# Two normalized graph convolutions with residual, then a graph attention layer

A Trainium2 kernel in raw Bass, and a series of changes to it. Each change is traced through the code, then its result is given.

The kernel normalizes `x`, projects it and stores the scaled rows in `tab1`, while node sums are held transposed in `acc`. For each of two convolutions Pool gathers table rows by edge into the ring `G`, PE multiplies them by one-hot windows `sel` into two `agg` banks, and DVE adds each window into `acc`. `LAG` iterations behind, DVE builds `diag`, PE spreads it into `pD`, DVE scales into `tmp`, ACT applies Relu into `z`, and PE projects `z`. The first convolution sends its result through `tab` to `tab2` with stores issued by SP; the second adds the residual, normalizes, and stores `xo` into `xtab` and `ltab` for the final attention. Ordering between engines is by hand-counted semaphores, and a flag `bad` selects between the windowed loop and an edge-by-edge loop.

## The inputs

The reference program's inputs, by name, type and shape:

~~~text
x: float32 [12500, 256]
src: int32 [200000]
dst: int32 [200000]
L0_gnn_W_pre: float32 [256, 256]
L0_gnn_b_pre: float32 [256]
L0_gnn_W1: float32 [256, 256]
L0_gnn_b1: float32 [256]
L0_gnn_W2: float32 [256, 256]
L0_gnn_b2: float32 [256]
L0_gnn_W_post: float32 [256, 256]
L0_gnn_b_post: float32 [256]
L1_gnn_weight: float32 [256, 256]
L1_gnn_attn_l: float32 [4, 64]
L1_gnn_attn_r: float32 [4, 64]
~~~

## The kernel

This version passes the check below. Parts that the changes do not touch are left out, as marked.

~~~python
import concourse.bass as bass
from concourse import mybir
from contextlib import ExitStack
F32 = mybir.dt.float32
BF16 = mybir.dt.bfloat16
I32 = mybir.dt.int32
ALU = mybir.AluOpType
ACT = mybir.ActivationFunctionType
AX = mybir.AxisListType
P = 128
CPG = 4
WIN = 64
HALF = 2
GPI = 2 * HALF
CPH = CPG * HALF
CPI = 2 * CPH
RING = 4
LAG = 2
FB = 7
EPS = 1e-5
SLOPE = 0.01
def ceil(a, b):
    return -(-a // b)
def build_gnn(nc, x, src, dst, W_pre, b_pre, W1, b1, W2, b2, W_post, b_post, weight, attn_l,
              attn_r, out):
    N, D = x.shape
    E = src.shape[0]
    HEADS, DH = attn_l.shape
    KH = D // P
    TILES = ceil(N, P)
    LAST = N - (TILES - 1) * P
    NP = TILES * P
    ITERS = ceil(E, CPI * P)
    CHUNKS = ITERS * CPI
    GROUPS = ITERS * GPI
    FULL = E // P
    REST = E % P
    RAW = ceil(CHUNKS, P)
    XW = D + HEADS
    BATCHES = TILES // FB
    assert TILES % (2 * FB) == 0 and ITERS == TILES and KH == 2 and HEADS * DH == D
    assert RAW * P >= CHUNKS and GROUPS <= 512 and ITERS % 2 == 0 and LAG == 2
    tab1 = nc.dram_tensor("tab1", (NP, D), F32).ap()
    tab2 = nc.dram_tensor("tab2", (NP, D), F32).ap()
    xtab = nc.dram_tensor("xtab", (NP, XW), F32).ap()
    ltab = nc.dram_tensor("ltab", (NP, HEADS), F32).ap()
    dscr = nc.dram_tensor("dscr", (TILES, P), F32).ap()
    dst_row = dst.rearrange("(a e) -> a e", a=1)
    with ExitStack() as ctx:
        def sb(name, shape, dt=F32):
            return ctx.enter_context(nc.sbuf_tensor(name, shape, dt))
        def sem(name):
            return ctx.enter_context(nc.semaphore(name))
        acc = sb("acc", [P, KH, NP])
        accf = acc[:, :, :].rearrange("p h n -> p (h n)")
        idx = sb("idx", [P, CHUNKS + CPI], I32)
        fdst = sb("fdst", [P, TILES], I32)
        rel = sb("rel", [P, CHUNKS + CPI])
        base_i = sb("base_i", [1, GROUPS], I32)
        base_bc = sb("base_bc", [P, GROUPS])
        iota = sb("iota", [P, P])
        ident = sb("ident", [P, P])
        ones = sb("ones", [P, P])
        ones_b = sb("ones_b", [P, P], BF16)
        dinv = sb("dinv", [P, TILES])
        G = sb("G", [P, RING * CPH, D])
        sel = sb("sel", [P, RING * CPH, WIN])
        selb = sel[:, 0:CPI // 2, :].bitcast(BF16).rearrange("p (j) w -> p (j w)")\
            .rearrange("p (j w) -> p j w", w=WIN)
        stage = sb("stage", [P, RING * CPH], I32)
        Wc = sb("Wc", [P, KH, D])
        W2s = sb("W2s", [P, KH, D])
        Wp = sb("Wp", [P, KH, D])
        Wx = sb("Wx", [P, KH, D + 2 * HEADS])
        bc_bc = sb("bc_bc", [P, D])
        bp_bc = sb("bp_bc", [P, D])
        b1c = sb("b1c", [P, KH])
# ... lines 78 to 82 left out
        tab = sb("tab", [P, 2, FB, D])
        diag = sb("diag", [P, P])
        tmp = sb("tmp", [P, KH, P])
        z = sb("z", [P, KH, P])
# ... lines 87 to 89 left out
        rs = sb("rs", [P, 2, 4, FB])
        drs = accf[:, 0:3 * TILES].rearrange("p (a t) -> p a t", a=3)
        degr = accf[0:TILES, 4 * TILES:4 * TILES + P]
        nrm = sb("nrm", [P, 2, 2, FB])
# ... lines 94 to 103 left out
        RW = RAW * P
# ... lines 105 to 123 left out
        agg = [ctx.enter_context(nc.psum_tensor(f"agg{i}", [P, 512], F32)) for i in range(2)]
        pD = ctx.enter_context(nc.psum_tensor("pD", [P, 512], F32))
        pA = [ctx.enter_context(nc.psum_tensor(f"pA{i}", [P, 512], F32)) for i in range(2)]
        pT = [ctx.enter_context(nc.psum_tensor(f"pT{i}", [P, 512], F32)) for i in range(2)]
        pX = ctx.enter_context(nc.psum_tensor("pX", [P, 512], F32))
# ... lines 129 to 211 left out
        def hold(eng, name, signal, value):
            eng.wait_ge(signal, value)
            eng.sem_inc(s_passed[name], 1)
        def cols(t):
            return bass.ds(t * P, P)
        def staged(c, s):
            return c * (ITERS // 2 + (s < 2)) + 1
        def iterations(eng, body):
            for r in range(2):
                body(r, r, False)
            with eng.Fori(1, ITERS // 2) as u:
                for r in range(2):
                    body(u * 2 + r, r, True, u)
        @block.sync
        def _(sp):
# ... lines 227 to 247 left out
            def load_batch(n, b, tiles):
                sp.dma_start(xin[:, b, 0:tiles, :],
                             x[bass.ds(n * (FB * P), tiles * P), :].rearrange("(t p) d -> p t d", p=P))\
                  .then_inc(p_x[b], 16)
            def store_batch(n, b):
                sp.dma_start(tab1[bass.ds(n * (FB * P), FB * P), :].rearrange("(t p) d -> p t d", p=P),
                             tab[:, b, :, :]).then_inc(p_w[b], 16)
            load_batch(0, 0, FB)
# ... lines 256 to 260 left out
            def sequence(i, loads):
                for b in range(2):
                    sp.wait_ge(p_h, i * (2 * FB) + FB * (b + 1))
                    if loads[b]:
                        load_batch(i * 2 + 2 + b, b, loads[b])
                    sp.wait_ge(p_tab, i * (2 * FB) + FB * (b + 1))
                    store_batch(i * 2 + b, b)
            SEQS = BATCHES // 2
# ... lines 269 to 273 left out
            with sp.Fori(0, TILES) as t:
                sp.wait_ge(c1_tab, t + 1)
                sp.dma_start(tab2[cols(t), :], tab[:, 0, 0, :]).then_inc(c1_w, 16)
            sp.dma_start(xin[:, 0, 0, :], x[0:P, :]).then_inc(c2_x, 16)
            def store_x(t):
                sp.wait_ge(c2_xo, t + 1)
                sp.dma_start(xtab[cols(t), :], xo[:, 0:XW]).then_inc(c2_w, 16)
                sp.dma_start(ltab[cols(t), :], xo[:, XW:XW + HEADS]).then_inc(c2_w, 16)
            with sp.Fori(0, TILES - 2) as t:
                sp.wait_ge(c2_x1, t + 1)
# ... lines 284 to 290 left out
            def store_out(b, q, tiles):
                sp.dma_start(out[bass.ds(b * FB * P, tiles * P), :].rearrange("(t p) d -> p t d", p=P),
                             ob[:, q, 0:tiles, :]).then_inc(f_out[q], 16)
            with sp.Fori(0, BATCHES // 2 - 1) as j:
# ... lines 295 to 305 left out
        def _(pool):
            pool.memset(ones[:, :], 1.0)
            pool.memset(ones_b[:, :], 1.0)
            pool.memset(ident[:, :], 0.0).then_inc(s_const, 1)
            pool.iota(iota[:, :], [[1, P]], base=0, channel_multiplier=0,
                      allow_small_or_imprecise_dtypes=True).then_inc(s_const, 1)
            pool.wait_ge(s_const, 2)
            pool.affine_select(out=ident[:, :], in_=ident[:, :], compare_op=ALU.not_equal, fill=1.0,
                               base=0, pattern=[[-1, P]], channel_multiplier=1).then_inc(s_const, 1)
            pool.iota(gchk[:, 1, :].rearrange("p (i g) -> p i g", g=GPI), [[P, ITERS], [0, GPI]],
                      base=(1 - LAG) * P, channel_multiplier=0,
                      allow_small_or_imprecise_dtypes=True).then_inc(s_gate, 1)
            def gather(to, table, index):
                return pool.indirect_dma_start(out=to, out_offset=None, in_=table,
                                               in_offset=bass.IndirectOffsetOnAxis(ap=index, axis=0))
            pool.wait_ge(s_flag, 1)
            bad = pool.value_load(flag_i[0:1, 0:1], min_val=0, max_val=1)
            for q in range(2):
                pool.wait_ge(p_w[q], 16 * (BATCHES // 2))
            with pool.If(bad == 0):
                for c, table in enumerate((tab1, tab2)):
                    if c:
                        pool.wait_ge(c1_w, 16 * TILES)
                    with pool.Fori(0, ITERS // 2) as u:
                        for s in range(RING):
                            hold(pool, "pool", g_idx[s], u + staged(c, s))
                            for j in range(CPH * s, CPH * (s + 1)):
                                gather(G[:, j, :], table, stage[:, j:j + 1]).then_inc(g_in[s], 16)
            with pool.Else():
                for c, table in enumerate((tab1, tab2)):
                    if c:
                        pool.wait_ge(c1_w, 16 * TILES)
                    with pool.Fori(0, FULL + (REST > 0)) as k:
                        hold(pool, "pool", w_idx, k + (c * (FULL + (REST > 0)) + 1))
                        gather(G[:, 0, :], table, stage[:, 0:1]).then_inc(w_in, 16)
            pool.wait_ge(c2_w, 32 * TILES)
            with pool.Fori(0, BATCHES // 2) as j:
                for q in range(2):
                    hold(pool, "pool", f_idx[q], j + 1)
                    for t in range(FB):
                        gather(xg[:, q, t, :], xtab, fst[:, q, 0, t:t + 1]).then_inc(f_in[q], 16)
                        gather(lg[:, q, t, :], ltab, fst[:, q, 1, t:t + 1]).then_inc(f_in[q], 16)
        @block.scalar
        def _(act):
            def relu_ln(o, i, b, m):
                return act.activation(o, i, ACT.Relu, bias=nrm[:, b, 1, m:m + 1], scale=nrm[:, b, 0, m:m + 1])
            def root(b, n, var, sd, at):
                act.wait_ge(var, at)
                act.activation(rs[:, b, 1, 0:n], rs[:, b, 0, 0:n], ACT.Sqrt).then_inc(sd, 1)
            root(0, FB, p_var, p_sd, 1)
            act.wait_ge(s_degc, 1)
            act.activation(drs[:, 1, :], drs[:, 0, :], ACT.Sqrt).then_inc(s_droot, 1)
            def sequence(i, first, last):
                done = i * (2 * FB)
                for m in range(2 * FB + 2):
                    if m == 5:
                        root(1, FB, p_var, p_sd, i * 2 + 2)
                    if m < 2 * FB:
                        if m % FB == 0:
                            act.wait_ge(p_ln, i * 2 + m // FB + 1)
                        relu_ln(h[:, m % 2, :], xin[:, m // FB, m % FB, :], m // FB, m % FB).then_inc(p_h, 1)
                    if 1 <= m <= 2 * FB:
                        act.wait_ge(p_hT, done + m)
                        act.copy(hT[:, (m - 1) % 2, :, :].rearrange("p k n -> p (k n)"),
                                 pT[(m - 1) % 2][:, 0:D]).then_inc(p_hTc, 1)
                    if m >= 2:
                        n = m - 2
                        if n % FB == 0 and not first:
                            act.wait_ge(p_w[n // FB], 16 * i)
                        act.wait_ge(p_t, done + n + 1)
                        act.activation(tab[:, n // FB, n % FB, :], tsb[:, n % 2, :], ACT.Copy,
                                       scale=dinv[:, bass.ds(i * (2 * FB) + n, 1)]).then_inc(p_tab, 1)
                    if m == 2 * FB - 1 and not last:
                        root(0, FB, p_var, p_sd, i * 2 + 3)
            sequence(0, True, False)
            with act.Fori(1, BATCHES // 2 - 1) as i:
                sequence(i, False, False)
            sequence(BATCHES // 2 - 1, False, True)
            for b in range(2):
                act.wait_ge(p_w[b], 16 * (BATCHES // 2))
            act.wait_ge(s_bload, 48)
            act.wait_ge(s_flag, 1)
            def tile_relu(c, t):
                T = t + c * TILES
                b = b2c if c else b1c
                act.wait_ge(c_tmp, T + 1)
                act.activation(z[:, 0, :], tmp[:, 0, :], ACT.Relu, bias=b[:, 0:1])
                act.activation(z[:, 1, :], tmp[:, 1, :], ACT.Relu, bias=b[:, 1:2]).then_inc(c_z, 1)
            def tile_rest(c, t):
                T = t + c * TILES
                if c == 0:
                    act.wait_ge(c_a, T + 1)
                    act.activation(tab[:, 0, 0, :], pA[0][:, 0:D], ACT.Copy,
                                   scale=dinv[:, bass.ds(t, 1)]).then_inc(c1_tab, 1)
                    act.wait_ge(c1_tT, t + 1)
                    act.copy(acc[:, :, cols(t)], pT[0][:, 0:D].rearrange("p (k n) -> p k n", k=KH))\
                       .then_inc(c1_acc, 1)
                    act.wait_ge(c1_w, 16 * t + 16)
                else:
                    root(0, 1, c2_var, c2_sd, t + 1)
                    act.wait_ge(c2_ln, t + 1)
                    relu_ln(h[:, 0, :].rearrange("p (k n) -> p k n", k=KH), acc[:, :, cols(t)], 0, 0)\
                        .then_inc(c2_h, 1)
                    act.wait_ge(c2_hT, t + 1)
                    act.copy(hT[:, 0, :, :].rearrange("p k n -> p (k n)"), pT[0][:, 0:D]).then_inc(c2_hTc, 1)
                    act.wait_ge(c2_px, t + 1)
                    act.copy(xo[:, :], pX[:, 0:D + 2 * HEADS]).then_inc(c2_xo, 1)
                    act.wait_ge(c2_w, 32 * t + 32)
            bad = act.value_load(flag_i[0:1, 0:1], min_val=0, max_val=1)
            with act.If(bad == 0):
                for c in range(2):
                    def put(i, r):
                        for q in range(2):
                            n = 2 * r + q
                            act.copy(stage[:, CPH * n:CPH * (n + 1)],
                                     idx[:, bass.ds(i * CPI + q * CPH, CPH)]).then_inc(g_idx[n], 1)
                    def iteration(i, r, consuming, u=0):
                        if consuming:
                            tile_relu(c, i - LAG)
                        if consuming or c or r:
                            act.wait_ge(g_agg, i * GPI + c * GROUPS)
                        put(i + 1, 1 - r)
                        if consuming:
                            tile_rest(c, i - LAG)
# ... lines 430 to 436 left out
            with act.Else():
                for c in range(2):
                    C = FULL + (REST > 0)
                    act.copy(stage[:, 0:1], idx[:, 0:1]).then_inc(w_idx, 1)
                    with act.Fori(1, C) as k:
                        act.wait_ge(w_done, k + c * C)
                        act.copy(stage[:, 0:1], idx[:, bass.ds(k, 1)]).then_inc(w_idx, 1)
                    with act.Fori(0, TILES) as t:
                        tile_relu(c, t)
                        tile_rest(c, t)
            def put_f(b, q):
                act.copy(fst[:, q, 0, :], fdst[:, bass.ds(b * FB, FB)])
                act.copy(fst[:, q, 1, :], idx[:, bass.ds(b * FB, FB)]).then_inc(f_idx[q], 1)
            put_f(0, 0)
            put_f(1, 1)
            def exps(j, q):
                act.wait_ge(f_sh, 2 * j + q + 1)
                act.activation(sm[:, 3, :, :], sm[:, 2, :, :], ACT.Exp).then_inc(f_e, 1)
# ... lines 455 to 462 left out
        def _(pe):
            def transposes(to, of, last):
                for k in range(KH):
                    ins = pe.transpose(to[:, k * P:(k + 1) * P], of(k), ident[:, :])
                ins.then_inc(last, 1)
            def dense(to, lhsT, w, last):
                n = w.shape[-1]
                for k in range(KH):
                    ins = pe.matmul(to[:, 0:n], lhsT(k), w[:, k, :], start=(k == 0), stop=(k == KH - 1))
                ins.then_inc(last, 1)
# ... lines 473 to 475 left out
            for f in (rawf_s, rawf_d):
                for k in range(0, RAW, 4):
# ... lines 478 to 480 left out
                    for m in range(w):
                        ins = pe.transpose(agg[n % 2][:, m * P:(m + 1) * P],
                                           f[:, (k + m) * P:(k + m + 1) * P], ident[:, :])
                    ins.then_inc(s_rawT, 1)
                    n += 1
# ... lines 486 to 491 left out
            for k in range(KH):
                for m in range(KH):
                    ins = pe.transpose(pT[k][:, m * P:(m + 1) * P], wpre[:, m, k * P:(k + 1) * P], ident[:, :])
            ins.then_inc(s_wT, 1)
            pe.wait_ge(s_wTc, 1)
# ... lines 497 to 507 left out
            with pe.If(bad == 0):
                with pe.Fori(0, ITERS) as i:
                    for g in range(GPI):
# ... lines 511 to 513 left out
                        for j in range(CPG):
                            ins = pe.matmul(agg[g % 2][:, 0:WIN], ones_b[:, :], selb[:, g * CPG + j, :],
                                            start=(j == 0), stop=(j == CPG - 1))
                        ins.then_inc(d_agg, 1)
            pe.wait_ge(s_din, 16)
            pe.transpose(pX[:, 0:TILES], degr, ident[0:TILES, 0:TILES]).then_inc(s_degT, 1)
            def sequence(i):
                done = i * (2 * FB)
                for m in range(2 * FB + 2):
                    if m < 2 * FB:
                        pe.wait_ge(p_h, done + m + 1)
                        transposes(pT[m % 2], lambda k: h[:, m % 2, k * P:(k + 1) * P], p_hT)
                    if 1 <= m <= 2 * FB:
                        q = (m - 1) % 2
                        pe.wait_ge(p_hTc, done + m)
                        dense(pA[q], lambda k: hT[:, q, k, :], Wc[:, :, :], p_a)
                    if m >= 2:
                        n = m - 2
                        pe.wait_ge(p_tab, done + n + 1)
                        transposes(agg[n % 2], lambda k: tab[:, n // FB, n % FB, k * P:(k + 1) * P], p_tT)
            pe.wait_ge(s_wcc, 1)
            with pe.Fori(0, BATCHES // 2) as i:
                sequence(i)
            pe.wait_ge(p_acc, TILES)
            def spread(c, t):
                pe.wait_ge(c_diag, t + (c * TILES + 1))
                pe.matmul(pD[:, 0:P], ones[:, :], diag[:, :], start=True, stop=True).then_inc(c_dbc, 1)
            def project(c, t):
                pe.wait_ge(c_z, t + (c * TILES + 1))
                dense(pA[0], lambda k: z[:, k, :], (Wp if c else W2s)[:, :, :], c_a)
            def turn(c, t):
                if c == 0:
                    pe.wait_ge(c1_tab, t + 1)
                    transposes(pT[0], lambda k: tab[:, 0, 0, k * P:(k + 1) * P], c1_tT)
                else:
                    pe.wait_ge(c2_h, t + 1)
                    transposes(pT[0], lambda k: h[:, 0, k * P:(k + 1) * P], c2_hT)
            def attention(c, t):
                if c:
                    pe.wait_ge(c2_hTc, t + 1)
                    dense(pX, lambda k: hT[:, 0, k, :], Wx[:, :, :], c2_px)
            def consume(c, t):
                for step in (spread, project, turn, attention):
                    step(c, t)
            def group(c, i, r, g, u):
# ... lines 559 to 564 left out
                for k in range(KH):
                    for j in range(first, first + CPG):
                        ins = pe.matmul(agg[g % 2][:, k * WIN:(k + 1) * WIN],
                                        G[:, j, k * P:(k + 1) * P], sel[:, j, :],
                                        start=(j == first), stop=(j == first + CPG - 1))
# ... lines 570 to 573 left out
                    def iteration(i, r, consuming, u=0):
                        for g in range(GPI + 1):
                            if consuming and g in order:
                                order[g](c, i - LAG)
                            if g < GPI:
                                group(c, i, r, g, u)
# ... lines 580 to 582 left out
            with pe.Else():
                for c in range(2):
                    C = FULL + (REST > 0)
# ... lines 586 to 591 left out
        def _(dve):
            class Chain:
                def __init__(self, sem, at=0):
                    self.sem, self.at = sem, at
                def __call__(self, ins, more=0, apart=False):
                    self.at += 1
                    ins.then_inc(self.sem, 1)
                    if apart:
                        hold(dve, "dve", self.sem, self.at + more)
                    else:
                        dve.wait_ge(self.sem, self.at + more)
            link = Chain(s_dve)
            dve.memset(raw_s, 0)
            dve.memset(raw_d, 0).then_inc(s_pad, 1)
# ... lines 606 to 619 left out
            dve.wait_ge(s_based, 1)
            link(dve.tensor_scalar(base_bc[:, :], pX[:, 0:GROUPS], float(NP - WIN), None, ALU.min))
            link(dve.tensor_copy(base_i[0:1, :], base_bc[0:1, :]))
            relv = rel[:, 0:CHUNKS].rearrange("p (g j) -> p g j", j=CPG)
# ... lines 624 to 638 left out
            dve.wait_ge(s_vsum, 1)
            dve.tensor_scalar(flag_i[0:1, 0:1], pX[0:1, 0:1], 0.0, None, ALU.is_gt).then_inc(s_flag, 1)
            link(dve.memset(rel[:, FULL + (REST > 0):], -1.0))
            if REST:
# ... lines 643 to 651 left out
            for k in range(KH):
                for a in range(2):
                    ins = dve.tensor_tensor(prod[:, k, a, :], Wx[:, k, 0:D], attn[:, a, :], ALU.mult)
            link(ins)
            for k in range(KH):
                for a in range(2):
# ... lines 658 to 662 left out
            dve.wait_ge(s_wcc, 1)
            link(dve.memset(deg, 1.0))
            dve.wait_ge(s_flag, 1)
            bad = dve.value_load(flag_i[0:1, 0:1], min_val=0, max_val=1)
            def polish(to, r, v, t, step):
                step(dve.tensor_tensor(t, r, r, ALU.mult))
                step(dve.tensor_tensor(t, t, v, ALU.mult))
                step(dve.tensor_scalar(t, t, -0.5, 1.5, ALU.mult, ALU.add))
                step(dve.tensor_tensor(to, r, t, ALU.mult))
            def variance(b, n, var):
                dve.tensor_scalar(rs[:, b, 0, 0:n], mv[:, b, 0:n, 1], EPS, None, ALU.add).then_inc(var, 1)
            def rstd(b, n, sd, at, link, last):
                dve.wait_ge(sd, at)
                link(dve.reciprocal(rs[:, b, 2, 0:n], rs[:, b, 1, 0:n]))
                polish(nrm[:, b, 0, 0:n], rs[:, b, 2, 0:n], rs[:, b, 0, 0:n], rs[:, b, 3, 0:n], link)
                dve.scalar_tensor_tensor(out=nrm[:, b, 1, 0:n], in0=mv[:, b, 0:n, 0], scalar=-1.0,
                                         in1=nrm[:, b, 0, 0:n], op0=ALU.mult, op1=ALU.mult).then_inc(last, 1)
            def moments(b, tiles, of, chain, more):
                for m in tiles:
                    for k in range(KH):
                        ins = dve.bn_stats(stats[:, m, k, :], of(m, k))
                chain(ins, more, apart=True)
                for m in tiles:
                    ins = dve.bn_aggr(mv[:, b, m, :], stats[:, m, :, :])
                return ins
            def of_batch(b):
                return lambda m, k: xin[:, b, m, k * P:(k + 1) * P]
            PAIRS = [range(m, min(m + 2, FB)) for m in range(0, FB, 2)]
# ... lines 691 to 698 left out
            def select(to, i, s, q, last):
                dve.tensor_tensor(to[:, s * CPH:(s + 1) * CPH, :],
                                  rel[:, bass.ds(i * CPI + q * CPH, CPH)].unsqueeze(2).to_broadcast([P, CPH, WIN]),
                                  iota[:, 0:WIN].unsqueeze(1).to_broadcast([P, CPH, WIN]),
                                  ALU.is_equal).then_inc(last, 1)
            def windows(g, n):
                _, values = nc.values_load_multi_w_load_instructions(
                    base_i[0:1, bass.ds(g, n)], engines=[mybir.EngineType.DVE], min_val=0,
                    max_val=NP - WIN, skip_runtime_bounds_check_because="bases are node numbers, held at NP - WIN")
                return values
            with dve.If(bad == 0):
                select(selb, 0, 0, 0, d_sel[0])
                select(selb, 0, 1, 1, d_sel[1])
                dve.sem_inc(d_add, 2)
                with dve.Fori(0, ITERS) as i:
                    at = windows(i * GPI, GPI)
                    for g in range(GPI):
                        b = at[g]
                        dve.wait_ge(d_agg, i * GPI + (g + 1))
                        dve.wait_ge(d_add, i * GPI + (g + 2))
                        dve.tensor_tensor(acc[:, 1, bass.ds(b, WIN)], acc[:, 1, bass.ds(b, WIN)],
                                          agg[g % 2][:, 0:WIN], ALU.add).then_inc(d_add, 1)
                        if g % HALF == HALF - 1:
                            select(selb, i + 1, g // HALF, g // HALF, d_sel[g // HALF])
                dve.wait_ge(d_add, GROUPS + 2)
            with dve.Else():
                with dve.Fori(0, E) as e:
                    n = dve.value_load(dst_row[0:1, bass.ds(e, 1)], min_val=0, max_val=N - 1)
                    dve.tensor_scalar(acc[:, 1, bass.ds(n, 1)], acc[:, 1, bass.ds(n, 1)], 1.0, None, ALU.add)\
                       .then_inc(w_deg, 1)
                    dve.wait_ge(w_deg, e + 1)
            dve.sem_inc(s_deg, 1)
            dve.wait_ge(s_degT, 1)
            dve.tensor_copy(drs[:, 0, :], pX[:, 0:TILES]).then_inc(s_degc, 1)
            dve.wait_ge(s_droot, 1)
            link(dve.reciprocal(drs[:, 1, :], drs[:, 1, :]))
            polish(dinv[:, :], drs[:, 1, :], drs[:, 0, :], drs[:, 2, :], link)
            def sequence(i, last):
                done = i * (2 * FB)
                chain = Chain(p_dve)
                more = i * 20 + 10
                for m in range(2 * FB + 2):
                    if 1 <= m <= 2 * FB:
                        q = (m - 1) % 2
                        dve.wait_ge(p_a, done + m)
                        dve.tensor_tensor(tsb[:, q, :], pA[q][:, 0:D], bc_bc[:, :], ALU.add).then_inc(p_t, 1)
                    if m >= 2:
                        n = m - 2
                        dve.wait_ge(p_tT, done + n + 1)
                        dve.tensor_copy(acc[:, :, cols(done + n)],
                                        agg[n % 2][:, 0:D].rearrange("p (k n) -> p k n", k=KH)).then_inc(p_acc, 1)
                    for b, at in ((1, 0), (0, 9)):
                        if b == 0 and last:
                            continue
                        if m == at:
                            dve.wait_ge(p_x[b], 16 * i + (16 if b else 32) + (16 if b and last else 0))
                        if at <= m < at + len(PAIRS):
                            ins = moments(b, PAIRS[m - at], of_batch(b), chain, more)
                            if m == at + len(PAIRS) - 1:
                                chain(ins, more)
                                variance(b, FB, p_var)
                        if m == (5 if b else 2 * FB):
                            rstd(b, FB, p_sd, i * 2 + (2 if b else 3), lambda x: chain(x, more), p_ln)
                assert chain.at == (10 if last else 20)
            with dve.Fori(0, BATCHES // 2 - 1) as i:
                sequence(i, False)
            sequence(BATCHES // 2 - 1, True)
            dve.wait_ge(p_acc, TILES)
            def scaled(c, t):
                T = t + c * TILES
                dve.tensor_scalar(diag[:, :], ident[:, :], dinv[:, bass.ds(t, 1)], None, ALU.mult)\
                   .then_inc(c_diag, 1)
                dve.wait_ge(c_dbc, T + 1)
                dve.tensor_tensor(tmp[:, :, :], acc[:, :, cols(t)],
                                  pD[:, 0:P].unsqueeze(1).to_broadcast([P, KH, P]), ALU.mult).then_inc(c_tmp, 1)
            def residual(c, t):
                T = t + c * TILES
                if c:
                    chain = Chain(c2_dve)
                    more = t * 9
                    dve.wait_ge(c2_x, 16 * t + 16)
                    chain(dve.tensor_tensor(tsb[:, 0, :], xin[:, 0, 0, :], bp_bc[:, :], ALU.add), more)
                    dve.wait_ge(c_a, T + 1)
                    chain(dve.tensor_tensor(acc[:, :, cols(t)],
                                            pA[0][:, 0:D].rearrange("p (k n) -> p k n", k=KH),
                                            tsb[:, 0, :].rearrange("p (k n) -> p k n", k=KH), ALU.add), more)
                    dve.sem_inc(c2_x1, 1)
                    chain(moments(0, range(1), lambda m, k: acc[:, k, cols(t)], chain, more), more)
                    variance(0, 1, c2_var)
                    rstd(0, 1, c2_sd, t + 1, lambda x: chain(x, more), c2_ln)
                    assert chain.at == 9
            with dve.If(bad == 0):
                dve.sem_inc(g_add, 2)
                for c in range(2):
                    if c:
                        dve.wait_ge(c1_acc, TILES)
                    for q in range(2):
                        select(sel, 0, q, q, g_sel[q])
                    def iteration(i, r, consuming, u=0):
                        if consuming:
                            dve.wait_ge(g_add, i * GPI + (c * GROUPS + 2))
                            scaled(c, i - LAG)
                        at = windows(i * GPI, GPI)
                        for g in range(GPI):
                            if g % HALF == 0:
                                s = 2 * (1 - r) + g // HALF
                                select(sel, i + 1, s, g // HALF, g_sel[s])
                            n = i * GPI + (c * GROUPS + g)
                            dve.wait_ge(g_agg, n + 1)
                            dve.wait_ge(g_add, n + 2)
                            dve.tensor_tensor(acc[:, :, bass.ds(at[g], WIN)], acc[:, :, bass.ds(at[g], WIN)],
                                              agg[g % 2][:, 0:KH * WIN].rearrange("p (k n) -> p k n", k=KH),
                                              ALU.add).then_inc(g_add, 1)
                            if consuming and g == 1:
                                residual(c, i - LAG)
                    iterations(dve, iteration)
                    dve.wait_ge(g_add, (c + 1) * GROUPS + 2)
                    with dve.Fori(TILES - LAG, TILES) as t:
                        scaled(c, t)
                        residual(c, t)
            with dve.Else():
                C = FULL + (REST > 0)
                for c in range(2):
                    if c:
                        dve.wait_ge(c1_acc, TILES)
                    def edges(k, n):
                        dve.wait_ge(w_T, k + (c * C + 1))
                        dve.tensor_copy(tmp[:, :, :], pT[0][:, 0:D].rearrange("p (k n) -> p k n", k=KH))\
                           .then_inc(w_c, 1)
                        hold(dve, "dve", w_c, k + (c * C + 1))
                        with dve.Fori(0, n) as j:
                            d = dve.value_load(dst_row[0:1, bass.ds(k * P + j, 1)], min_val=0, max_val=N - 1)
                            dve.tensor_tensor(acc[:, :, bass.ds(d, 1)], acc[:, :, bass.ds(d, 1)],
                                              tmp[:, :, bass.ds(j, 1)], ALU.add).then_inc(w_add, 1)
                            dve.wait_ge(w_add, k * P + j + (c * E + 1))
                        dve.sem_inc(w_done, 1)
                    with dve.Fori(0, FULL) as k:
                        edges(k, P)
                    if REST:
                        edges(FULL, REST)
                    with dve.Fori(0, TILES) as t:
                        scaled(c, t)
                        residual(c, t)
            def attend(j, first):
                chain = Chain(f_dve)
                more = j * 16
                for q in range(2):
                    b = 2 * j + q
                    dve.wait_ge(f_in[q], j * (32 * FB) + 32 * FB)
                    chain(dve.tensor_tensor(sm[:, 0, :, :], xg[:, q, :, D:XW], lg[:, q, :, :], ALU.add), more)
                    chain(dve.scalar_tensor_tensor(out=sm[:, 1, :, :], in0=sm[:, 0, :, :], scalar=SLOPE,
                                                   in1=sm[:, 0, :, :], op0=ALU.mult, op1=ALU.max), more)
                    chain(dve.tensor_reduce(sr[:, 0, :], sm[:, 1, :, :], axis=AX.X, op=ALU.max), more)
                    dve.tensor_tensor(sm[:, 2, :, :], sm[:, 1, :, :],
# ... lines 853 to 857 left out
                    chain(dve.tensor_tensor(sm[:, 4, :, :], sm[:, 3, :, :],
                                            sr[:, 2, :].unsqueeze(2).to_broadcast([P, FB, HEADS]), ALU.mult), more)
                    for f in range(FB):
                        ins = dve.tensor_tensor(wt[:, f, :].rearrange("p (h d) -> p h d", h=HEADS),
                                                xg[:, q, f, 0:D].rearrange("p (h d) -> p h d", h=HEADS),
                                                sm[:, 4, f, :].unsqueeze(2).to_broadcast([P, HEADS, DH]), ALU.mult)
                    chain(ins, more)
                    chain(dve.tensor_reduce(att[:, :, :], wt[:, :, :].rearrange("p f (h d) -> p f d h", h=HEADS),
# ... lines 866 to 868 left out
                    for k in range(KH):
                        ins = dve.tensor_tensor(
                            ob[:, q, :, k * P:(k + 1) * P].rearrange("p f (r d) -> p f r d", d=DH),
                            acc[:, k, bass.ds(b * (FB * P), FB * P)].rearrange("p (f r d) -> p f r d", f=FB, d=DH),
                            att[:, :, :].unsqueeze(2).to_broadcast([P, FB, P // DH, DH]), ALU.add)
                    ins.then_inc(f_ob, 1)
# ... lines 875 to 878 left out
_INS = ["x", "src", "dst", "L0_gnn_W_pre", "L0_gnn_b_pre", "L0_gnn_W1", "L0_gnn_b1", "L0_gnn_W2",
        "L0_gnn_b2", "L0_gnn_W_post", "L0_gnn_b_post", "L1_gnn_weight", "L1_gnn_attn_l",
        "L1_gnn_attn_r"]
def kernel(**inputs):
# ... lines 883 to 888 left out
    for name in _INS:
        a = _np.ascontiguousarray(inputs[name])
        arrays[f"in_{name}_dram"] = a
        args.append(nc.dram_tensor(f"in_{name}_dram", a.shape, _mybir.dt.from_np(a.dtype), kind="ExternalInput").ap())
    args.append(nc.dram_tensor("out_0_dram", inputs["x"].shape, F32, kind="ExternalOutput").ap())
# ... lines 894 to 897 left out
~~~

## The check

Each version is built for the chip and then run in the instruction-level simulator with its race detector on. The run must end, and the outputs must be finite and agree with the reference within bounds. A version can fail by a data race (a PSUM bank conflict among them), a semaphore race, a deadlock, NaN or inf, wrong values, a read of memory that it has not written, or a refusal by the build. The simulator fills memory that was never written with NaN and refuses most reads of bytes that still belong to an earlier tile.

## Change 1, to the kernel above

~~~diff
--- before.py
+++ after.py
@@ -9,7 +9,7 @@
 AX = mybir.AxisListType
 P = 128
 CPG = 4
-WIN = 64
+WIN = 48
 HALF = 2
 GPI = 2 * HALF
 CPH = CPG * HALF
@@ -62,7 +62,7 @@
         ident = sb("ident", [P, P])
         ones = sb("ones", [P, P])
         ones_b = sb("ones_b", [P, P], BF16)
-        dinv = sb("dinv", [P, TILES])
+        dinv = sb("dinv", [P, TILES + 1])
         G = sb("G", [P, RING * CPH, D])
         sel = sb("sel", [P, RING * CPH, WIN])
         selb = sel[:, 0:CPI // 2, :].bitcast(BF16).rearrange("p (j) w -> p (j w)")\
@@ -394,13 +394,13 @@
             def tile_rest(c, t):
                 T = t + c * TILES
                 if c == 0:
+                    act.wait_ge(c1_w, t * 16)
                     act.wait_ge(c_a, T + 1)
                     act.activation(tab[:, 0, 0, :], pA[0][:, 0:D], ACT.Copy,
                                    scale=dinv[:, bass.ds(t, 1)]).then_inc(c1_tab, 1)
                     act.wait_ge(c1_tT, t + 1)
                     act.copy(acc[:, :, cols(t)], pT[0][:, 0:D].rearrange("p (k n) -> p k n", k=KH))\
                        .then_inc(c1_acc, 1)
-                    act.wait_ge(c1_w, 16 * t + 16)
                 else:
                     root(0, 1, c2_var, c2_sd, t + 1)
                     act.wait_ge(c2_ln, t + 1)
@@ -408,9 +408,9 @@
                         .then_inc(c2_h, 1)
                     act.wait_ge(c2_hT, t + 1)
                     act.copy(hT[:, 0, :, :].rearrange("p k n -> p (k n)"), pT[0][:, 0:D]).then_inc(c2_hTc, 1)
+                    act.wait_ge(c2_w, t * 32)
                     act.wait_ge(c2_px, t + 1)
                     act.copy(xo[:, :], pX[:, 0:D + 2 * HEADS]).then_inc(c2_xo, 1)
-                    act.wait_ge(c2_w, 32 * t + 32)
             bad = act.value_load(flag_i[0:1, 0:1], min_val=0, max_val=1)
             with act.If(bad == 0):
                 for c in range(2):
@@ -536,7 +536,7 @@
                 sequence(i)
             pe.wait_ge(p_acc, TILES)
             def spread(c, t):
-                pe.wait_ge(c_diag, t + (c * TILES + 1))
+                pe.wait_ge(c_diag, t + (c * (TILES + 1) + 1))
                 pe.matmul(pD[:, 0:P], ones[:, :], diag[:, :], start=True, stop=True).then_inc(c_dbc, 1)
             def project(c, t):
                 pe.wait_ge(c_z, t + (c * TILES + 1))
@@ -731,8 +731,9 @@
             dve.wait_ge(s_degT, 1)
             dve.tensor_copy(drs[:, 0, :], pX[:, 0:TILES]).then_inc(s_degc, 1)
             dve.wait_ge(s_droot, 1)
+            dve.memset(dinv[:, TILES:], 0.0)
             link(dve.reciprocal(drs[:, 1, :], drs[:, 1, :]))
-            polish(dinv[:, :], drs[:, 1, :], drs[:, 0, :], drs[:, 2, :], link)
+            polish(dinv[:, 0:TILES], drs[:, 1, :], drs[:, 0, :], drs[:, 2, :], link)
             def sequence(i, last):
                 done = i * (2 * FB)
                 chain = Chain(p_dve)
@@ -764,13 +765,15 @@
                 sequence(i, False)
             sequence(BATCHES // 2 - 1, True)
             dve.wait_ge(p_acc, TILES)
+            def diagonal(t):
+                dve.tensor_scalar(diag[:, :], ident[:, :], dinv[:, bass.ds(t, 1)], None, ALU.mult)\
+                   .then_inc(c_diag, 1)
             def scaled(c, t):
                 T = t + c * TILES
-                dve.tensor_scalar(diag[:, :], ident[:, :], dinv[:, bass.ds(t, 1)], None, ALU.mult)\
-                   .then_inc(c_diag, 1)
                 dve.wait_ge(c_dbc, T + 1)
                 dve.tensor_tensor(tmp[:, :, :], acc[:, :, cols(t)],
                                   pD[:, 0:P].unsqueeze(1).to_broadcast([P, KH, P]), ALU.mult).then_inc(c_tmp, 1)
+                diagonal(t + 1)
             def residual(c, t):
                 T = t + c * TILES
                 if c:
@@ -792,6 +795,7 @@
                 for c in range(2):
                     if c:
                         dve.wait_ge(c1_acc, TILES)
+                    diagonal(0)
                     for q in range(2):
                         select(sel, 0, q, q, g_sel[q])
                     def iteration(i, r, consuming, u=0):
@@ -836,6 +840,7 @@
                         edges(k, P)
                     if REST:
                         edges(FULL, REST)
+                    diagonal(0)
                     with dve.Fori(0, TILES) as t:
                         scaled(c, t)
                         residual(c, t)
~~~

The change narrows WIN to 48, builds `diag` one tile ahead through a new `diagonal` function, with `dinv` one column wider, and moves the ACT waits on `c1_w` and `c2_w` ahead of the writes they guard. Two things are to be checked: whether `diagonal(TILES)` and the next convolution's `diagonal(0)` write `diag` in a synchronized order, and whether `tab` and `xo` are rewritten only after their earlier stores land.

In `c = 0`, `diagonal(0)` and the TILES calls `diagonal(t + 1)` in `scaled` raise `c_diag` TILES + 1 times. Inside the convolution each rewrite follows `dve.wait_ge(c_dbc, T + 1)`, which `spread` raises after waiting for the preceding `diag`. The last write, `diagonal(TILES)`, has no `spread` behind it.

DVE next meets `dve.wait_ge(c1_acc, TILES)`. ACT's last `c1_acc` goes back through `c1_tT`, `c1_tab`, `c_a`, `c_z` and `c_tmp` to the `tmp` write, which DVE issues just before `diagonal(TILES)`. The wait therefore says nothing about that write, and `diagonal(0)` of `c = 1` writes the same `diag`. The Trainium skill's page "VectorE: DVE Perf Modes" says the DRAIN between instructions is not a data-visibility fence, so queue position does not replace a wait.

Tile t's write of `tab` waits for `c1_w` at 16t, which is t stores, and `xo` waits for `c2_w` at 32t, two stores for each earlier tile. Those guards hold. The two writes of `diag` at the convolution boundary remain unsynchronized.

Verdict: it fails with a data race.

Result: the version failed with a data race.

~~~text
RaceCondition: Single-core race (core 0)
WRITE(diag) without proper synchronization with prior op WRITE(diag) which is DVE instruction #2015, but this WRITE is only synchronized with DVE instructions through #2014.
Prior Instruction I-3183 : DVE TensorScalarPtr out=[dt.float32@diag_set:[[128, 128], [1, 128]]] in=[dt.float32@ident_set:[[128, 128], [1, 128]], dt.float32@dinv_set:R[DVE_tmp_3186][[99, 128], [1, 1]]] op0=AluOpType.mult reverse0=False op1=AluOpType.bypass reverse1=False apply_transpose=False is_tensor_scalar_addr=False is_scalar_tensor_tensor=False is_tensor_tensor_scan=False negate_second_output=False  update:S[c_diag]++1
[cut]
~~~

## Change 2, to the kernel above

~~~diff
--- before.py
+++ after.py
@@ -9,7 +9,7 @@
 AX = mybir.AxisListType
 P = 128
 CPG = 4
-WIN = 64
+WIN = 40
 HALF = 2
 GPI = 2 * HALF
 CPH = CPG * HALF
@@ -45,6 +45,7 @@
     xtab = nc.dram_tensor("xtab", (NP, XW), F32).ap()
     ltab = nc.dram_tensor("ltab", (NP, HEADS), F32).ap()
     dscr = nc.dram_tensor("dscr", (TILES, P), F32).ap()
+    drows = nc.dram_tensor("drows", (TILES, P), F32).ap()
     dst_row = dst.rearrange("(a e) -> a e", a=1)
     with ExitStack() as ctx:
         def sb(name, shape, dt=F32):
@@ -338,7 +339,7 @@
                     with pool.Fori(0, FULL + (REST > 0)) as k:
                         hold(pool, "pool", w_idx, k + (c * (FULL + (REST > 0)) + 1))
                         gather(G[:, 0, :], table, stage[:, 0:1]).then_inc(w_in, 16)
-            pool.wait_ge(c2_w, 32 * TILES)
+            pool.wait_ge(c2_w, 32 * TILES + 32)
             with pool.Fori(0, BATCHES // 2) as j:
                 for q in range(2):
                     hold(pool, "pool", f_idx[q], j + 1)
@@ -383,6 +384,9 @@
             sequence(BATCHES // 2 - 1, False, True)
             for b in range(2):
                 act.wait_ge(p_w[b], 16 * (BATCHES // 2))
+            act.sem_inc(c_z, 1)
+            act.sem_inc(c1_w, 16)
+            act.sem_inc(c2_w, 32)
             act.wait_ge(s_bload, 48)
             act.wait_ge(s_flag, 1)
             def tile_relu(c, t):
@@ -394,13 +398,13 @@
             def tile_rest(c, t):
                 T = t + c * TILES
                 if c == 0:
+                    act.wait_ge(c1_w, t * 16 + 16)
                     act.wait_ge(c_a, T + 1)
                     act.activation(tab[:, 0, 0, :], pA[0][:, 0:D], ACT.Copy,
                                    scale=dinv[:, bass.ds(t, 1)]).then_inc(c1_tab, 1)
                     act.wait_ge(c1_tT, t + 1)
                     act.copy(acc[:, :, cols(t)], pT[0][:, 0:D].rearrange("p (k n) -> p k n", k=KH))\
                        .then_inc(c1_acc, 1)
-                    act.wait_ge(c1_w, 16 * t + 16)
                 else:
                     root(0, 1, c2_var, c2_sd, t + 1)
                     act.wait_ge(c2_ln, t + 1)
@@ -408,9 +412,9 @@
                         .then_inc(c2_h, 1)
                     act.wait_ge(c2_hT, t + 1)
                     act.copy(hT[:, 0, :, :].rearrange("p k n -> p (k n)"), pT[0][:, 0:D]).then_inc(c2_hTc, 1)
+                    act.wait_ge(c2_w, t * 32 + 32)
                     act.wait_ge(c2_px, t + 1)
                     act.copy(xo[:, :], pX[:, 0:D + 2 * HEADS]).then_inc(c2_xo, 1)
-                    act.wait_ge(c2_w, 32 * t + 32)
             bad = act.value_load(flag_i[0:1, 0:1], min_val=0, max_val=1)
             with act.If(bad == 0):
                 for c in range(2):
~~~

The change sets WIN to 40, declares a scratch tensor `drows`, raises `c_z`, `c1_w` and `c2_w` once from ACT, and moves the per-tile store waits ahead of the writes. Two things are to be checked: whether `project` reads `z` only after both of that tile's Relu activations finish, and whether the pool waits on `c1_w` cover every store into `tab2` before its gathers.

`tile_relu` writes `z` with two Relu activations, and the second raises `c_z` by 1. `project(0, 0)` waits for `c_z` at 1 before its matmuls read `z`. The new `act.sem_inc(c_z, 1)` has already supplied that 1, so PE is let through before tile 0's activations have written `z`.

On the other side, `tile_relu` waits only for `c_tmp`. DVE raises it after `c_dbc`, which `spread` raises, and `spread` stands before `project` on PE. That chain ends ahead of the matmuls, so the first Relu overwrites `z` with no order against their read. A `z` read too early may also spoil the outputs, but these are compared only at the end, while the race arises at the Relu.

Pool still waits for `16 * TILES` on `c1_w` in both branches. ACT's extra 16 plus TILES - 1 stores meet that count, so the last store into `tab2` is uncovered, a second fault. It lies at the end of the first convolution; `z` collides at that convolution's first tile.

Verdict: it fails with a data race.

Result: the version failed with a data race.

~~~text
RaceCondition: Single-core race (core 0)
WRITE(z) without proper synchronization with prior op READ(z) which is PE instruction #2269, but this WRITE is only synchronized with PE instructions through #2260.
Prior Instruction I-1793 :  PE Matmult wait:S[c_z]>=R[PE_tmp_1767] out=[dt.float32@pA0_set:[[512, 128], [1, 256]]] in=[dt.float32@W2s_set:[[512, 128], [1, 256]], dt.float32@z_set:[[256, 128], [1, 128]]] start_tensor_calc=True stop_tensor_calc=False tile_size=(128, 128) tile_position=(0, 0) 
Current Instruction I-997 : ACT Activation wait:S[c_tmp]>=R[Activation_tmp_994] out=[dt.float32@z_set:[[256, 128], [1, 128]]] in=[dt.float32@tmp_set:[[256, 128], [1, 128]], dt.float32@b1c_set:[[2, 128], [1, 1]], 1, 0] func=ActivationFunctionType.Relu 
~~~

## Change 3, to the kernel above

~~~diff
--- before.py
+++ after.py
@@ -9,7 +9,7 @@
 AX = mybir.AxisListType
 P = 128
 CPG = 4
-WIN = 64
+WIN = 48
 HALF = 2
 GPI = 2 * HALF
 CPH = CPG * HALF
@@ -62,7 +62,7 @@
         ident = sb("ident", [P, P])
         ones = sb("ones", [P, P])
         ones_b = sb("ones_b", [P, P], BF16)
-        dinv = sb("dinv", [P, TILES])
+        dinv = sb("dinv", [P, TILES + 1])
         G = sb("G", [P, RING * CPH, D])
         sel = sb("sel", [P, RING * CPH, WIN])
         selb = sel[:, 0:CPI // 2, :].bitcast(BF16).rearrange("p (j) w -> p (j w)")\
@@ -334,11 +334,11 @@
             with pool.Else():
                 for c, table in enumerate((tab1, tab2)):
                     if c:
-                        pool.wait_ge(c1_w, 16 * TILES)
+                        pool.wait_ge(c1_w, 16 * TILES + 16)
                     with pool.Fori(0, FULL + (REST > 0)) as k:
                         hold(pool, "pool", w_idx, k + (c * (FULL + (REST > 0)) + 1))
                         gather(G[:, 0, :], table, stage[:, 0:1]).then_inc(w_in, 16)
-            pool.wait_ge(c2_w, 32 * TILES)
+            pool.wait_ge(c2_w, 32 * TILES + 32)
             with pool.Fori(0, BATCHES // 2) as j:
                 for q in range(2):
                     hold(pool, "pool", f_idx[q], j + 1)
@@ -383,6 +383,8 @@
             sequence(BATCHES // 2 - 1, False, True)
             for b in range(2):
                 act.wait_ge(p_w[b], 16 * (BATCHES // 2))
+            act.sem_inc(c1_w, 16)
+            act.sem_inc(c2_w, 32)
             act.wait_ge(s_bload, 48)
             act.wait_ge(s_flag, 1)
             def tile_relu(c, t):
@@ -394,13 +396,13 @@
             def tile_rest(c, t):
                 T = t + c * TILES
                 if c == 0:
+                    act.wait_ge(c1_w, t * 16 + 16)
                     act.wait_ge(c_a, T + 1)
                     act.activation(tab[:, 0, 0, :], pA[0][:, 0:D], ACT.Copy,
                                    scale=dinv[:, bass.ds(t, 1)]).then_inc(c1_tab, 1)
                     act.wait_ge(c1_tT, t + 1)
                     act.copy(acc[:, :, cols(t)], pT[0][:, 0:D].rearrange("p (k n) -> p k n", k=KH))\
                        .then_inc(c1_acc, 1)
-                    act.wait_ge(c1_w, 16 * t + 16)
                 else:
                     root(0, 1, c2_var, c2_sd, t + 1)
                     act.wait_ge(c2_ln, t + 1)
@@ -408,9 +410,9 @@
                         .then_inc(c2_h, 1)
                     act.wait_ge(c2_hT, t + 1)
                     act.copy(hT[:, 0, :, :].rearrange("p k n -> p (k n)"), pT[0][:, 0:D]).then_inc(c2_hTc, 1)
+                    act.wait_ge(c2_w, t * 32 + 32)
                     act.wait_ge(c2_px, t + 1)
                     act.copy(xo[:, :], pX[:, 0:D + 2 * HEADS]).then_inc(c2_xo, 1)
-                    act.wait_ge(c2_w, 32 * t + 32)
             bad = act.value_load(flag_i[0:1, 0:1], min_val=0, max_val=1)
             with act.If(bad == 0):
                 for c in range(2):
@@ -536,7 +538,7 @@
                 sequence(i)
             pe.wait_ge(p_acc, TILES)
             def spread(c, t):
-                pe.wait_ge(c_diag, t + (c * TILES + 1))
+                pe.wait_ge(c_diag, t + (c * (TILES + 1) + 1))
                 pe.matmul(pD[:, 0:P], ones[:, :], diag[:, :], start=True, stop=True).then_inc(c_dbc, 1)
             def project(c, t):
                 pe.wait_ge(c_z, t + (c * TILES + 1))
@@ -731,8 +733,9 @@
             dve.wait_ge(s_degT, 1)
             dve.tensor_copy(drs[:, 0, :], pX[:, 0:TILES]).then_inc(s_degc, 1)
             dve.wait_ge(s_droot, 1)
+            dve.memset(dinv[:, TILES:], 0.0)
             link(dve.reciprocal(drs[:, 1, :], drs[:, 1, :]))
-            polish(dinv[:, :], drs[:, 1, :], drs[:, 0, :], drs[:, 2, :], link)
+            polish(dinv[:, 0:TILES], drs[:, 1, :], drs[:, 0, :], drs[:, 2, :], link)
             def sequence(i, last):
                 done = i * (2 * FB)
                 chain = Chain(p_dve)
@@ -764,13 +767,15 @@
                 sequence(i, False)
             sequence(BATCHES // 2 - 1, True)
             dve.wait_ge(p_acc, TILES)
+            def diagonal(t):
+                dve.tensor_scalar(diag[:, :], ident[:, :], dinv[:, bass.ds(t, 1)], None, ALU.mult)\
+                   .then_inc(c_diag, 1)
             def scaled(c, t):
                 T = t + c * TILES
-                dve.tensor_scalar(diag[:, :], ident[:, :], dinv[:, bass.ds(t, 1)], None, ALU.mult)\
-                   .then_inc(c_diag, 1)
                 dve.wait_ge(c_dbc, T + 1)
                 dve.tensor_tensor(tmp[:, :, :], acc[:, :, cols(t)],
                                   pD[:, 0:P].unsqueeze(1).to_broadcast([P, KH, P]), ALU.mult).then_inc(c_tmp, 1)
+                diagonal(t + 1)
             def residual(c, t):
                 T = t + c * TILES
                 if c:
@@ -792,6 +797,8 @@
                 for c in range(2):
                     if c:
                         dve.wait_ge(c1_acc, TILES)
+                        dve.wait_ge(c_diag, TILES + 1)
+                    diagonal(0)
                     for q in range(2):
                         select(sel, 0, q, q, g_sel[q])
                     def iteration(i, r, consuming, u=0):
@@ -821,6 +828,7 @@
                 for c in range(2):
                     if c:
                         dve.wait_ge(c1_acc, TILES)
+                        dve.wait_ge(c_diag, TILES + 1)
                     def edges(k, n):
                         dve.wait_ge(w_T, k + (c * C + 1))
                         dve.tensor_copy(tmp[:, :, :], pT[0][:, 0:D].rearrange("p (k n) -> p k n", k=KH))\
@@ -836,6 +844,7 @@
                         edges(k, P)
                     if REST:
                         edges(FULL, REST)
+                    diagonal(0)
                     with dve.Fori(0, TILES) as t:
                         scaled(c, t)
                         residual(c, t)
~~~

The change narrows WIN to 48, builds `diag` a tile ahead, raises `c1_w` and `c2_w` once from ACT, and shifts or moves waits on them. Two things are to be checked: whether the two `diag` writes at the convolution boundary are ordered by the wait on `c_diag`, and whether the pool wait on `c1_w` in each branch covers the last store into `tab2`.

In `c = 0`, `diagonal(0)` and TILES calls `diagonal(t + 1)` bring `c_diag` to TILES + 1, the last raise coming from `diagonal(TILES)`. DVE's `dve.wait_ge(c_diag, TILES + 1)` stands before `diagonal(0)` of `c = 1` in both branches, so the earlier write is complete first. `spread` then waits for t + TILES + 2, the matching count. The boundary is ordered.

`act.sem_inc(c1_w, 16)` gives `c1_w` its first 16, and each of SP's TILES stores into `tab2` adds 16, so the last store brings it to 16 * TILES + 16. Pool's Else branch waits for that number. Under `with pool.If(bad == 0):` the line is still `pool.wait_ge(c1_w, 16 * TILES)`, which 16 + 16 * (TILES - 1) meets.

The `hold` on `g_idx[s]` follows ACT's `put`, and ACT's own last wait on `c1_w` in `tile_rest` is (TILES - 1) * 16 + 16 = 16 * TILES, also one store short. With `bad == 0`, Pool gathers from `tab2` unordered against the last tile's store.

Verdict: it fails with a data race.

Result: the version failed with a data race.

~~~text
RaceCondition: Single-core race (core 0)
READ(tab2) without proper synchronization with prior op WRITE(tab2) that updates c1_w to 1584, but this READ only waited on c1_w >= 1568. Both are SDMA packets (numbered per (queue, engine) ring, over the whole run, in the order their producers registered them): prior is packets on HWDGE queue of SP (qSPDynamicHW) engines 0,1,2,3,4,5,6,7,8,9,10,11,12,13,14,15 (#145 on engine 0); current is packet #1569 on SWDGE queue 0 (qPoolDynamic) engine 7: different DMA queues, and nothing but a waited semaphore orders packets across queues. Remedy: wait the earlier DMA's semaphore before issuing the later [cut]
[cut]
~~~

## Change 4, to the kernel above

~~~diff
--- before.py
+++ after.py
@@ -394,13 +394,13 @@
             def tile_rest(c, t):
                 T = t + c * TILES
                 if c == 0:
+                    act.wait_ge(c1_w, t * 16)
                     act.wait_ge(c_a, T + 1)
                     act.activation(tab[:, 0, 0, :], pA[0][:, 0:D], ACT.Copy,
                                    scale=dinv[:, bass.ds(t, 1)]).then_inc(c1_tab, 1)
                     act.wait_ge(c1_tT, t + 1)
                     act.copy(acc[:, :, cols(t)], pT[0][:, 0:D].rearrange("p (k n) -> p k n", k=KH))\
                        .then_inc(c1_acc, 1)
-                    act.wait_ge(c1_w, 16 * t + 16)
                 else:
                     root(0, 1, c2_var, c2_sd, t + 1)
                     act.wait_ge(c2_ln, t + 1)
~~~

The change moves ACT's wait on `c1_w` from the end of the first convolution's `tile_rest` to its start, with the count lowered by one store. Two things are to be checked: whether each write of `tab[:, 0, 0, :]` follows completion of the previous tile's store to `tab2`, and whether the last tile's store is still waited for before `tab2` is gathered or `tab` is reused.

SP's loop waits for `c1_tab` at t + 1, then stores `tab[:, 0, 0, :]` to `tab2` and adds 16 to `c1_w`. Before tile t's activation only stores 0 to t - 1 can have been issued, because store t needs the `c1_tab` raise of that same activation. Their full sum is 16t, exactly the new `act.wait_ge(c1_w, t * 16)`, so every earlier store has finished reading `tab`. For t = 0 the count is 0, and the older stores to `tab1` were already waited for with `16 * (BATCHES // 2)` on both `p_w`. PE's read of the previous tile is covered by `act.wait_ge(c1_tT, t + 1)` in that tile.

The last store brings `c1_w` to 16 * TILES. Pool waits for `16 * TILES` in both branches before its first gather from `tab2`, and that total needs every increment of every store. With `c = 1`, `tile_rest` takes its other arm, which writes `rs`, `h`, `hT` and `xo` and leaves `tab` alone; DVE reuses `tab` in the final attention only after waiting for `f_in`, which Pool's gathers raise behind that wait on `c1_w`, so the last store keeps its source.

Verdict: it passes the check.

Result: the version passed the check.

## Change 5, on top of change 4

~~~diff
--- before.py
+++ after.py
@@ -9,7 +9,7 @@
 AX = mybir.AxisListType
 P = 128
 CPG = 4
-WIN = 64
+WIN = 48
 HALF = 2
 GPI = 2 * HALF
 CPH = CPG * HALF
@@ -62,7 +62,7 @@
         ident = sb("ident", [P, P])
         ones = sb("ones", [P, P])
         ones_b = sb("ones_b", [P, P], BF16)
-        dinv = sb("dinv", [P, TILES])
+        dinv = sb("dinv", [P, TILES + 1])
         G = sb("G", [P, RING * CPH, D])
         sel = sb("sel", [P, RING * CPH, WIN])
         selb = sel[:, 0:CPI // 2, :].bitcast(BF16).rearrange("p (j) w -> p (j w)")\
@@ -325,7 +325,7 @@
             with pool.If(bad == 0):
                 for c, table in enumerate((tab1, tab2)):
                     if c:
-                        pool.wait_ge(c1_w, 16 * TILES)
+                        pool.wait_ge(c1_w, 16 * TILES + 16)
                     with pool.Fori(0, ITERS // 2) as u:
                         for s in range(RING):
                             hold(pool, "pool", g_idx[s], u + staged(c, s))
@@ -334,11 +334,11 @@
             with pool.Else():
                 for c, table in enumerate((tab1, tab2)):
                     if c:
-                        pool.wait_ge(c1_w, 16 * TILES)
+                        pool.wait_ge(c1_w, 16 * TILES + 16)
                     with pool.Fori(0, FULL + (REST > 0)) as k:
                         hold(pool, "pool", w_idx, k + (c * (FULL + (REST > 0)) + 1))
                         gather(G[:, 0, :], table, stage[:, 0:1]).then_inc(w_in, 16)
-            pool.wait_ge(c2_w, 32 * TILES)
+            pool.wait_ge(c2_w, 32 * TILES + 32)
             with pool.Fori(0, BATCHES // 2) as j:
                 for q in range(2):
                     hold(pool, "pool", f_idx[q], j + 1)
@@ -383,6 +383,8 @@
             sequence(BATCHES // 2 - 1, False, True)
             for b in range(2):
                 act.wait_ge(p_w[b], 16 * (BATCHES // 2))
+            act.sem_inc(c1_w, 16)
+            act.sem_inc(c2_w, 32)
             act.wait_ge(s_bload, 48)
             act.wait_ge(s_flag, 1)
             def tile_relu(c, t):
@@ -394,7 +396,7 @@
             def tile_rest(c, t):
                 T = t + c * TILES
                 if c == 0:
-                    act.wait_ge(c1_w, t * 16)
+                    act.wait_ge(c1_w, t * 16 + 16)
                     act.wait_ge(c_a, T + 1)
                     act.activation(tab[:, 0, 0, :], pA[0][:, 0:D], ACT.Copy,
                                    scale=dinv[:, bass.ds(t, 1)]).then_inc(c1_tab, 1)
@@ -731,8 +733,9 @@
             dve.wait_ge(s_degT, 1)
             dve.tensor_copy(drs[:, 0, :], pX[:, 0:TILES]).then_inc(s_degc, 1)
             dve.wait_ge(s_droot, 1)
+            dve.memset(dinv[:, TILES:], 0.0)
             link(dve.reciprocal(drs[:, 1, :], drs[:, 1, :]))
-            polish(dinv[:, :], drs[:, 1, :], drs[:, 0, :], drs[:, 2, :], link)
+            polish(dinv[:, 0:TILES], drs[:, 1, :], drs[:, 0, :], drs[:, 2, :], link)
             def sequence(i, last):
                 done = i * (2 * FB)
                 chain = Chain(p_dve)
@@ -764,13 +767,15 @@
                 sequence(i, False)
             sequence(BATCHES // 2 - 1, True)
             dve.wait_ge(p_acc, TILES)
+            def diagonal(t):
+                dve.tensor_scalar(diag[:, :], ident[:, :], dinv[:, bass.ds(t, 1)], None, ALU.mult)\
+                   .then_inc(c_diag, 1)
             def scaled(c, t):
                 T = t + c * TILES
-                dve.tensor_scalar(diag[:, :], ident[:, :], dinv[:, bass.ds(t, 1)], None, ALU.mult)\
-                   .then_inc(c_diag, 1)
                 dve.wait_ge(c_dbc, T + 1)
                 dve.tensor_tensor(tmp[:, :, :], acc[:, :, cols(t)],
                                   pD[:, 0:P].unsqueeze(1).to_broadcast([P, KH, P]), ALU.mult).then_inc(c_tmp, 1)
+                diagonal(t + 1)
             def residual(c, t):
                 T = t + c * TILES
                 if c:
@@ -792,6 +797,8 @@
                 for c in range(2):
                     if c:
                         dve.wait_ge(c1_acc, TILES)
+                        dve.wait_ge(c_diag, TILES + 1)
+                    diagonal(0)
                     for q in range(2):
                         select(sel, 0, q, q, g_sel[q])
                     def iteration(i, r, consuming, u=0):
@@ -821,6 +828,7 @@
                 for c in range(2):
                     if c:
                         dve.wait_ge(c1_acc, TILES)
+                        dve.wait_ge(c_diag, TILES + 1)
                     def edges(k, n):
                         dve.wait_ge(w_T, k + (c * C + 1))
                         dve.tensor_copy(tmp[:, :, :], pT[0][:, 0:D].rearrange("p (k n) -> p k n", k=KH))\
@@ -836,6 +844,7 @@
                         edges(k, P)
                     if REST:
                         edges(FULL, REST)
+                    diagonal(0)
                     with dve.Fori(0, TILES) as t:
                         scaled(c, t)
                         residual(c, t)
~~~

The change narrows WIN to 48, builds `diag` a tile ahead with a wait on `c_diag` between convolutions, and raises `c1_w` and `c2_w` once from ACT, shifting several waits to match. Two things are to be checked: whether ACT's wait on `c2_w` after the `xo` copy still covers that tile's two stores, and whether `diag` is rewritten only after `spread` has read it.

`act.sem_inc(c2_w, 32)` gives `c2_w` 32 before any store. `store_x(t)` then adds 16 for `xtab` and 16 for `ltab`, both reading `xo`. After the `xo` copy ACT still has `act.wait_ge(c2_w, 32 * t + 32)`. For t = 0 the early 32 meets it with neither store landed. Tile 1's copy into `xo` then waits for `c2_hT` and `c2_px`, which PE raises from `h` and `hT`; neither reports SP's stores. The copy is unordered against tile 0's `xtab` store, still a reader of `xo`.

In `scaled`, `dve.wait_ge(c_dbc, T + 1)` precedes `diagonal(t + 1)`, so `spread` has read `diag` before the rewrite. Yet `spread` keeps `t + (c * TILES + 1)` although `c = 0` now raises `c_diag` TILES + 1 times: in `c = 1` it is one short, a second fault. With `bad == 0`, `spread(1, 0)` comes behind groups reading `sel` selected after `diagonal(0)`, and `spread(1, 1)` behind `turn(1, 0)`, whose `c2_h` goes back to `residual` after `diagonal(1)`. The overwrite of `xo` is therefore met first.

Verdict: it fails with a data race.

Result: the version failed with a data race.

~~~text
RaceCondition: Single-core race (core 0)
WRITE(xo) without proper synchronization with prior op READ(xo) that updates c2_w to 48, but this WRITE only waited on c2_w >= 32. The prior op is SDMA packets on HWDGE queue of SP (qSPDynamicHW) engines 0,1,2,3,4,5,6,7,8,9,10,11,12,13,14,15 (#148 on engine 0).
Prior Instruction I-184 :  SP DMACopy out=[dt.float32@xtab_set:R[SP_tmp_182][[260, 128], [1, 260]], R64[SP_bcreg1_lo:SP_bcreg1_hi]] in=[dt.float32@xo_set:[[264, 128], [1, 260]], R64[SP_bcreg1_lo:SP_bcreg1_hi]] queue=qSPDynamicHW mode=Copy oob_is_err=True cce_op=AluOpType.bypass single_packet=False ant_dge_precooked=True  update:S[c2_w]+=16
Current Instruction I-1216 : ACT TensorCopy wait:S[c2_px]>=R[Activation_tmp_1126] out=[dt.float32@xo_set:[[264, 128], [1, 264]]] in=[dt.float32@pX_set:[[512, 128], [1, 264]]]  update:S[c2_xo]++1
~~~

## Change 6, to the kernel above

~~~diff
--- before.py
+++ after.py
@@ -400,7 +400,6 @@
                     act.wait_ge(c1_tT, t + 1)
                     act.copy(acc[:, :, cols(t)], pT[0][:, 0:D].rearrange("p (k n) -> p k n", k=KH))\
                        .then_inc(c1_acc, 1)
-                    act.wait_ge(c1_w, 16 * t + 16)
                 else:
                     root(0, 1, c2_var, c2_sd, t + 1)
                     act.wait_ge(c2_ln, t + 1)
~~~

The change deletes ACT's wait on `c1_w` at the end of the first convolution's branch of `tile_rest`. Two things are to be checked: whether the pool wait on `c1_w` alone ensures that all of `tab2` has landed before it is gathered, and whether the remaining waits keep ACT from rewriting `tab[:, 0, 0, :]` until the previous tile's store has read it.

SP issues TILES stores into `tab2`, and each adds 16 to `c1_w`. Pool's `pool.wait_ge(c1_w, 16 * TILES)` stands in both branches ahead of the gathers for `c = 1`. That total is reached only when all increments of all stores have arrived, and the Trainium skill's page "DMA: Bandwidth & Descriptors" says the full count means that the data has landed. The gathers themselves are covered by Pool alone.

Each store reads `tab[:, 0, 0, :]` after `c1_tab` reaches t + 1. ACT raises `c1_tab` with the activation that fills `tab`, then waits for `c1_tT`, copies into `acc`, and leaves the tile. For tile 1 it passes `c_tmp`, raised by DVE, and `c_a`, raised by PE's `project`, and writes the same `tab[:, 0, 0, :]` again. `c1_tT` shows that PE's transposes have read `tab`; SP's DMA is a separate reader whose completion is told by `c1_w`, and the deleted line was ACT's wait for it. Tile 1's activation thus overwrites `tab` with no order against tile 0's store.

Verdict: it fails with a data race.

Result: the version failed with a data race.

~~~text
RaceCondition: Single-core race (core 0)
WRITE(tab) without proper synchronization with prior op READ(tab) that updates c1_w to 16, but this WRITE only waited on c1_w >= 0. The prior op is SDMA packets on HWDGE queue of SP (qSPDynamicHW) engines 0,1,2,3,4,5,6,7,8,9,10,11,12,13,14,15 (#48 on engine 0).
Prior Instruction I-158 :  SP DMACopy out=[dt.float32@tab2_set:R[SP_tmp_156][[256, 128], [1, 256]], R64[SP_bcreg1_lo:SP_bcreg1_hi]] in=[dt.float32@tab_set:[[3584, 128], [1, 256]], R64[SP_bcreg1_lo:SP_bcreg1_hi]] queue=qSPDynamicHW mode=Copy oob_is_err=True cce_op=AluOpType.bypass single_packet=False ant_dge_precooked=True  update:S[c1_w]+=16
[cut]
~~~
